# A change to a kernel

A Trainium2 kernel in raw Bass. Each change is traced through the code before it is run; then its result is given, and at the end why.

## The kernel

This version passes the check below. Parts that the changes do not touch are left out, as marked.

~~~python
import concourse.bass as bass
from concourse import mybir
from contextlib import ExitStack
F32 = mybir.dt.float32
BF16 = mybir.dt.bfloat16
F16 = mybir.dt.float16
ALU = mybir.AluOpType
ACT = mybir.ActivationFunctionType
AX = mybir.AxisListType
P = 128
C = 256
CK = C // P
CH = 512
TT = CH // P
HEADS, KVH, HD = 16, 4, 16
REP = HEADS // KVH
KW = KVH * HD
NE = 8
DI, DS, DTR = 512, 16, 16
# ... lines 20 to 31 left out
    def sb(self, name, shape, dtype=F32):
        return self.ctx.enter_context(self.nc.sbuf_tensor(f"{self.tag}_{name}", shape, dtype))
    def sem(self, name):
        self.sems.append(self.nc.alloc_semaphore(f"{self.tag}_{name}"))
        return self.sems[-1]
# ... lines 37 to 47 left out
def hold(eng, sem, value, passed):
    eng.wait_ge(sem, value)
    eng.sem_inc(passed, 1)
# ... lines 51 to 54 left out
def make_constants(nc, psum, ident, spread, unscale, expand, w_norm, wqT, wkT, e_norm, expT, exp_high, exp_low):
    with Phase(nc, "const") as ph:
        sb, sem = ph.sb, ph.sem
# ... lines 58 to 67 left out
        made, w_in, squares, sums, largest, roots, small = (sem(n) for n in
                                                            ("made", "w_in", "squares", "sums", "largest", "roots", "small"))
        we_in, e_squares, e_sums, e_largest, e_roots, e_small, e_high, e_low, e_out = (
            sem(n) for n in ("we_in", "e_squares", "e_sums", "e_largest", "e_roots", "e_small", "e_high", "e_low", "e_out"))
        with nc.Block() as block:
# ... lines 73 to 87 left out
            def _(pool):
                nc.gpsimd.memset(ident[:, :], 0.0).then_inc(made, 1)
                pool.wait_ge(made, 1)
                nc.gpsimd.affine_select(out=ident[:, :], in_=ident[:, :], compare_op=ALU.not_equal, fill=1.0,
                                        base=0, pattern=[[-1, P]], channel_multiplier=1).then_inc(made, 1)
                pool.wait_ge(made, 2)
# ... lines 94 to 123 left out
            def _(dve):
# ... lines 125 to 130 left out
                nc.vector.tensor_scalar(root[:, :], root[:, :], C ** 0.5 / FULL, 1e-15, ALU.mult, ALU.add).then_inc(small, 1)
# ... lines 132 to 145 left out
                nc.vector.tensor_scalar(roote[:, :], roote[:, :], 1.0 / FULL, 1e-15, ALU.mult, ALU.add).then_inc(e_small, 1)
# ... lines 147 to 158 left out
def ffn_in(nc, tag, psum, ident, spread, x, t_out, qp, kp, v_out, w_norm, wqT, wkT, wvT, B, S):
# ... lines 160 to 162 left out
    with Phase(nc, tag) as ph:
        sb, sem = ph.sb, ph.sem
# ... lines 165 to 182 left out
        dve_passed, sp_passed = sem("dve_passed"), sem("sp_passed")
# ... lines 184 to 195 left out
        with nc.Block() as block:
# ... lines 197 to 236 left out
            def _(dve):
                def statistics(i, par):
# ... lines 239 to 241 left out
                    hold(dve, stats, 2 * TT * i + TT, dve_passed)
# ... lines 243 to 245 left out
                    nc.vector.tensor_scalar(va[:, :], mv[:, :, 1], 1e-5, None, ALU.add).then_inc(small, 1)
# ... lines 247 to 251 left out
                    nc.vector.tensor_scalar(vc[:, :], vb[:, :], 1e-6, None, ALU.add).then_inc(small, 1)
# ... lines 253 to 284 left out
            def _(pe):
                pe.wait_ge(w_in, 64)
                def turn(i):
# ... lines 288 to 294 left out
                turn(0)
                def step(i, par, nxt, more):
# ... lines 297 to 303 left out
                    if nxt:
                        turn(i + 1)
# ... lines 306 to 346 left out
PARTS = 3 * HD
SROWS = PARTS + 2
ROWS = P // 2
ONE = 2.0 ** 15
VW = 32
NEG = -3.0e38
def attention(nc, tag, psum, ident, unscale, qp, kp, v_in, ao, B, S):
    NT_Q = S // P
    NQB = S // CH
    N = B * KVH
    NBUF = 3
    assert N > 1 and (N - 1) % NBUF == 0
# ... lines 359 to 361 left out
    for i in range(NT_Q):
        for c in range(0, i + 1, TT):
            w = min(TT, i + 1 - c) * P
            for pairs in ((0, 1), (1, 2)) if 2 * w > CH else ((0, 2),):
                pieces += [(i, c, w, pairs, hh) for hh in range(2)]
    NP = len(pieces)
# ... lines 368 to 375 left out
    HALF = NT_Q // 2
    MR = REP * HALF
    NP0 = sum(i < HALF for i, _, _, _, _ in pieces)
    s_half = next(s for s in range(NB) if blocks[s][0] == NQB // 2)
    D = max(1, s_half - 4)
    width = [CH - max(diag(s), 0) * P for s in range(NB)]
    def back_close(s):
        back = s - LAG - 1
        if back >= 0 and closes(back):
            return blocks[back][0]
        if back < 0 and closes(NB + back):
            return NQB - 1
        return None
    def spread(todo, steps, beside):
        work = [2 * (pieces[n][2] * (pieces[n][3][1] - pieces[n][3][0]) + 64) for n in todo[::2]]
        room = [7 * width[s] + 400 for s in steps]
        total, got, out = sum(work) + sum(beside[s] for s in steps), 0, []
        used = 0
        for k, s in enumerate(steps):
            used += beside[s]
            due = total * sum(room[:k + 1]) / sum(room)
            n = got
            while n < len(work) and used + work[n] <= due + 1:
                used += work[n]
                n += 1
            if s == steps[-1]:
                n = len(work)
            out.append(todo[2 * got:2 * n])
            got = n
        return out
    beside = [900 * (back_close(s) is not None) for s in range(NB)]
    steps = list(range(NB))
    turned = [0]
    for s in steps:
        turned.append(turned[-1] + 7 * width[s] + 400)
    PUTS = 16 * 4
    T = (NP - NP * turned[D] // turned[NB]) // 2 * 2
    assert NP0 + 4 < T < NP
    head = spread(list(range(T)), steps[D:], beside)
    tail = spread(list(range(T, NP)), steps[:D], beside)
    F0 = D + next(k for k, todo in enumerate(head) if NP0 - 1 in todo)
    TURN1, TURN0 = D, max(F0, D) + 1
    assert TURN0 + 1 < NB
    def share(s, last=False):
        return [("tail", n) for n in tail[s]] if s < D else [] if last else [("head", n) for n in head[s - D]]
    U = {}
    for when in ("first", "middle", "last"):
        uses = []
        for s in range(NB):
            uses += share(s, when == "last")
            qb = back_close(s)
            if qb is not None and not (when == "first" and s <= LAG):
                uses += [("out", qb)]
            uses += [("max", 1)] * (s == TURN1) + [("max", 0)] * (s == TURN0 and when != "last")
        U[when] = [("gap", 0)] * (-len(uses) % 3) + uses
    place = {when: {use: n for n, use in enumerate(U[when])} for when in U}
    turn_bank = lambda when, use: 5 + place[when][use] % 3
    def out_of(it, qb):
        return it - 1 if qb == NQB - 1 else it
    def used_before(when, it, use):
        n = place[when][use] - 3
        if n >= 0 and U[when][n][0] != "gap":
            return it, U[when][n]
        if when == "first":
            return None
        return it - 1, U["middle"][-3:][place[when][use] % 3]
    with Phase(nc, tag) as ph:
        sb, sem = ph.sb, ph.sem
        Q = [sb(f"q{p}", [P, 2, REP // 2, HALF * P], F16) for p in range(NBUF)]
        K = [sb(f"k{p}", [P, S], F16) for p in range(NBUF)]
        V = [sb(f"v{p}", [P, S // P, VW]) for p in range(NBUF)]
        E = sb("e", [P, PB, REP, CH])
# ... lines 448 to 467 stand in the diff
            if rounds > 0:
                with eng.Fori(0, rounds) as j:
                    for r in range(1, NBUF + 1):
                        step(j * NBUF + r, r % NBUF, "middle")
            for r in range(1, NBUF + 1):
                step(rounds * NBUF + r, r % NBUF, "last" if r == NBUF else "middle")
        with nc.Block() as block:
            @block.sync
            def _(sp):
                def load(it, par):
                    q, k, v = Q[par], K[par], V[par]
                    for hh in range(2):
                        at = hh * ROWS
                        for row, n in ((0, 2), (2 * HD, 1)):
                            src = qp[bass.ds(it * REP, REP), 0:n, :, :].rearrange("(r h) p d t -> h (p d) r t", h=2)[hh]
                            for g in range(2):
                                sp.dma_start(q[at + row:at + row + n * HD, g, :, :], src[:, :, g * HALF * P:(g + 1) * HALF * P]
                                             ).then_inc(loaded[par], 16)
                        for n, part in enumerate((0, 0, 1)):
                            sp.dma_start(k[at + n * HD:at + (n + 1) * HD, :],
                                         kp[bass.ds(it, 1), part, :, :].rearrange("o d t -> (o d) t")).then_inc(loaded[par], 16)
                    sp.dma_start(v[:, :, 0:HD], v_in[bass.ds(it // KVH * S, S), bass.ds(it % KVH * HD, HD)].rearrange("(n p) d -> p n d", p=P)
                                 ).then_inc(loaded[par], 16)
                def put_maxima(it, par, g):
                    for part in range(2):
                        sp.wait_ge((m_high, m_low)[part], 2 * it + g + 1)
                        for hh in range(2):
                            at = hh * ROWS + PARTS + part
                            sp.dma_start(Q[par][at:at + 1, g, :, :], m2[hh * MR // 2:(hh + 1) * MR // 2, part, :]).then_inc(m_in, 16)
                def more(it):
                    return not isinstance(it, int) or it + 2 < N
                def store(it, qb):
                    b, g = it // KVH, it % KVH
                    sp.wait_ge(normed, it * NQB + qb + 1)
# ... lines 502 to 508 stand in the diff
                def step(it, par, when):
                    if when != "first":
                        store(it - 1, NQB - 1)
                    if more(it):
                        if when != "first":
                            hold(sp, pv, PV0 + it * NB, sp_passed)
                        load(it + 2, (par + 2) % NBUF)
                    for s in range(NB):
                        if s == TURN1 + 1:
                            put_maxima(it, par, 1)
                        if s == TURN0 + 1 and when != "last":
                            put_maxima(it + 1, (par + 1) % NBUF, 0)
                        qb = back_close(s)
                        if qb is not None and qb < NQB - 1:
                            store(it, qb)
                phase_steps(sp, step)
                store(N - 1, NQB - 1)
                sp.wait_ge(stored, 16 * NQB * N)
                sp.wait_ge(m_in, PUTS * 2 * N)
                for p in range(NBUF):
                    sp.wait_ge(loaded[p], LOADS * len(range(p, N, NBUF)))
# ... lines 530 to 538 stand in the diff
                        if diag(s) >= 0:
                            off = diag(s) * P
                            hold(pool, e_ready, E0 + 2 * (it * NB + s + 1), pool_passed)
                            part = E[:, s % PB, :, off:off + P]
                            nc.gpsimd.affine_select(out=part, in_=part, compare_op=ALU.is_ge, fill=0.0, base=0,
                                                    pattern=[[0, REP], [1, P]], channel_multiplier=-1).then_inc(masked, 1)
                phase_steps(pool, step)
# ... lines 546 to 552 stand in the diff
                        pe.wait_ge(m_red, T)
                        return
                    at, (kind, n) = found
                    if kind == "tail":
                        pe.wait_ge(m_red, at * NP + n + 1)
                    elif kind == "head":
                        pe.wait_ge(m_red, (at + 1) * NP + n + 1)
                    elif kind == "out":
                        pe.wait_ge(normed, out_of(at, n) * NQB + n + 1)
                    elif kind == "max":
                        pe.wait_ge(m_high, 2 * (at + 1 - n) + n + 1)
                        pe.wait_ge(m_low, 2 * (at + 1 - n) + n + 1)
                def maximum(par, n, turn):
# ... lines 566 to 578 stand in the diff
                        if (kind, n) == ("head", 0):
                            pe.wait_ge(loaded[(par + 1) % NBUF], LOADS * ((it + 1) // NBUF + 1))
                        bank_is_free(when, it, (kind, n))
                        maximum(par if kind == "tail" else (par + 1) % NBUF, n, turn_bank(when, (kind, n)))
                def turn_maxima(it, g, turn):
                    hold(pe, n_max, 2 * it + g + 1, pe_passed)
                    nc.tensor.transpose(psum[0:MR, turn, 0:P], nm[:, :, :].rearrange("p h i -> p (h i)"), ident[:, :]).then_inc(mT_ps, 1)
                def weighted(it, par, s):
                    qb, kb = blocks[s]
                    off = max(diag(s), 0) * P
                    pe.wait_ge(e_ready, E0 + 2 * (it * NB + s + 1))
                    if diag(s) >= 0:
                        n_diag = sum(diag(z) >= 0 for z in range(s + 1))
                        pe.wait_ge(masked, it * NQB * TT + n_diag)
                    if kb == 0:
                        pe.wait_ge(o_sb, it * NQB + qb)
                    for h in range(REP):
                        ins = nc.tensor.matmul(psum[32 * h:32 * h + VW, BANK_O, off:CH], V[par][:, kb, :],
                                               E[:, s % PB, h, off:CH], start=kb == 0, stop=closes(s),
                                               tile_position=(0, 32 * h))
                    ins.then_inc(pv, 1)
                def turn_output(it, qb, turn):
                    pe.wait_ge(o_sb, it * NQB + qb + 1)
                    for t in range(TT):
                        ins = nc.tensor.transpose(psum[:, turn, t * P:(t + 1) * P], O[:, t * P:(t + 1) * P], ident[:, :])
                    ins.then_inc(oT_ps, 1)
                pe.wait_ge(loaded[0], LOADS)
                for n in range(T):
                    if n >= 3:
                        pe.wait_ge(m_red, n - 2)
                    maximum(0, n, 5 + n % 3)
                    if n == NP0 + 1:
                        turn_maxima(0, 0, BANK_O)
                def step(it, par, when):
                    q, k = Q[par], K[par]
                    last = (par + 2) % NBUF
                    for s in range(NB):
                        qb, kb = blocks[s]
                        off = max(diag(s), 0) * P
                        if s == 0:
                            pe.wait_ge(m_in, PUTS * (2 * it + 1))
                        if s == s_half:
                            pe.wait_ge(m_in, PUTS * (2 * it + 2))
                        def score(h):
                            if h % 2 == 0:
                                pe.wait_ge(e_ready, E0 + 2 * (it * NB + s) + h // 2 - 1)
                            at = slice(h % 2 * ROWS, h % 2 * ROWS + SROWS)
                            ins = nc.tensor.matmul(psum[:, h, off:CH], k[at, kb * P:(kb + 1) * P],
                                                   q[at, qb * CH // (HALF * P), h // 2, qb * CH % (HALF * P) + off:qb * CH % (HALF * P) + CH],
                                                   start=True, stop=True, tile_position=(h % 2 * ROWS, 0))
                            if h % 2:
                                ins.then_inc(s_ps, 1)
                        todo = share(s, when == "last")
                        half = len(todo) // 4 * 2
                        score(0)
                        score(1)
                        score(2)
                        score(3)
                        maxima(when, it, par, todo[:half])
                        if s >= LAG:
                            weighted(it, par, s - LAG)
                        elif when != "first":
                            weighted(it - 1, last, NB + s - LAG)
                        maxima(when, it, par, todo[half:])
                        out = back_close(s)
                        if out is not None and not (when == "first" and s <= LAG):
                            bank_is_free(when, it, ("out", out))
                            turn_output(out_of(it, out), out, turn_bank(when, ("out", out)))
                        if s == TURN1:
                            bank_is_free(when, it, ("max", 1))
                            turn_maxima(it, 1, turn_bank(when, ("max", 1)))
                        if s == TURN0 and when != "last":
                            bank_is_free(when, it, ("max", 0))
                            turn_maxima(it + 1, 0, turn_bank(when, ("max", 0)))
                phase_steps(pe, step)
                for s in range(NB - LAG, NB):
                    weighted(N - 1, (N - 1) % NBUF, s)
                pe.wait_ge(m_red, N * NP)
                pe.wait_ge(m_low, 2 * N)
                pe.wait_ge(normed, N * NQB - 1)
                turn_output(N - 1, NQB - 1, 5)
            @block.scalar
            def _(act):
                def split_high(it, g, turn):
                    act.wait_ge(mT_ps, 2 * it + g + 1)
                    act.wait_ge(m_in, PUTS * (2 * it + g))
                    nc.scalar.activation(m2[:, 0, :], psum[0:MR, turn, 0:P], ACT.Copy, scale=1.0 / ONE).then_inc(m_high, 1)
                act.sem_inc(e_ready, E0)
                split_high(0, 0, BANK_O)
                def step(it, par, when):
                    for s in range(NB):
                        off = max(diag(s), 0) * P
                        for hp in range(2):
                            act.wait_ge(s_ps, 2 * (it * NB + s) + hp + 1)
                            if hp == 0:
                                act.wait_ge(pv, PV0 + it * NB + s - PB + 1)
                            nc.scalar.activation(E[:, s % PB, 2 * hp:2 * hp + 2, off:CH], psum[:, 2 * hp:2 * hp + 2, off:CH],
                                                 ACT.Exp, scale=unscale[:, 0:1]).then_inc(e_ready, 1)
                        if s >= LAG and closes(s - LAG):
                            output(it, s - LAG)
                        elif s < LAG and closes(NB + s - LAG) and when != "first":
                            output(it - 1, NB + s - LAG)
                        if s == TURN1:
                            split_high(it, 1, turn_bank(when, ("max", 1)))
                        if s == TURN0 and when != "last":
                            split_high(it + 1, 0, turn_bank(when, ("max", 0)))
                def output(it, s):
                    qb = blocks[s][0]
                    act.wait_ge(pv, PV0 + it * NB + s + 1)
                    act.wait_ge(oT_ps, it * NQB + qb)
                    nc.scalar.activation(O[:, :], psum[:, BANK_O, :], ACT.Copy).then_inc(o_sb, 1)
                phase_steps(act, step)
                output(N - 1, NB - 1)
            @block.vector
            def _(dve):
                for p in range(NBUF):
                    nc.vector.memset(V[p][:, :, HD:VW], 0.0).then_inc(made, 1)
                    nc.vector.memset(K[p][:, :], ONE).then_inc(made, 1)
                dve.wait_ge(made, 2 * NBUF)
# ... lines 698 to 712 stand in the diff
                def negate(it, g):
                    dve.wait_ge(m_red, it * NP + (NP if g else NP0))
                    dve.wait_ge(mT_ps, 2 * it + g)
                    nc.vector.tensor_reduce(nm[:, :, :], mx[:, :, g, :, :], AX.X, ALU.max, negate=True).then_inc(n_max, 1)
                def split_low(it, g, turn):
                    dve.wait_ge(m_high, 2 * it + g + 1)
                    nc.vector.scalar_tensor_tensor(m2[:, 1, :], psum[0:MR, turn, 0:P], 1.0 / ONE, m2[:, 0, :], ALU.mult, ALU.subtract
                                                   ).then_inc(m_low, 1)
                def normalise(it, qb, turn):
                    dve.wait_ge(oT_ps, it * NQB + qb + 1)
                    o = psum[:, turn, :].rearrange("p (t h d) -> p t h d", t=TT, h=REP)
                    dve.wait_ge(normed, it * NQB + qb)
                    nc.vector.reciprocal(rec[:, :, :], o[:, :, :, HD]).then_inc(recip, 1)
                    dve.wait_ge(recip, it * NQB + qb + 2)
                    dve.wait_ge(stored, 16 * (it * NQB + qb))
                    nc.vector.tensor_tensor(on[:, :, :, :], o[:, :, :, 0:HD],
# ... lines 729 to 734 stand in the diff
                        negate(0, 0)
                    if n == NP0 + 4:
                        split_low(0, 0, BANK_O)
                def step(it, par, when):
                    for s in range(NB):
                        if s == TURN1 + 1:
                            split_low(it, 1, turn_bank(when, ("max", 1)))
                        if s == TURN0 + 1 and when != "last":
                            split_low(it + 1, 0, turn_bank(when, ("max", 0)))
                        for kind, n in share(s, when == "last"):
                            reduce(it if kind == "tail" else it + 1, n, turn_bank(when, (kind, n)))
                        out = back_close(s)
                        if out is not None and not (when == "first" and s <= LAG):
                            normalise(out_of(it, out), out, turn_bank(when, ("out", out)))
                        if s == D - 1:
                            negate(it, 1)
                        if s == F0 and when != "last":
                            negate(it + 1, 0)
                phase_steps(dve, step)
                normalise(N - 1, NQB - 1, 5)
def ffn_out(nc, tag, psum, ident, expand, ao, t_in, x, x_out, w_norm, woT, gateT, exp_high, exp_low, n_chunks):
    NP = NE // 2
    GATE = 14
    ADDED0 = 6
    with Phase(nc, tag) as ph:
        sb, sem = ph.sb, ph.sem
        aos = [sb(f"aos{p}", [P, TT, C]) for p in range(2)]
        ts = [sb(f"ts{p}", [P, TT, C]) for p in range(2)]
        xs = [sb(f"xs{p}", [P, TT, C]) for p in range(2)]
        h = [sb(f"h{p}", [P, TT, C]) for p in range(2)]
        un = sb("un", [P, TT, C])
        aT = sb("aT", [P, CK, CH])
        uT = sb("uT", [P, CK, CH])
        uh = [sb(f"uh{p}", [P, CK, CH], F16) for p in range(2)]
        ul = [sb(f"ul{p}", [P, CK, CH], F16) for p in range(2)]
        acc = sb("acc", [P, 2, C])
        res = [sb(f"res{p}", [P, TT, C]) for p in range(2)]
        sq = sb("sq", [P, C])
        ss, va, ri, rs = (sb(n, [P, TT]) for n in ("ss", "va", "ri", "rs"))
        lg, ex, sel = (sb(n, [P, TT, NE]) for n in ("lg", "ex", "sel"))
        comb = [sb(f"comb{p}", [P, TT, NE]) for p in range(2)]
        gt, ge, gl, gu, above = (sb(n, [P, TT, NE, NE]) for n in ("gt", "ge", "gl", "gu", "above"))
        best, rank, den, rden = sb("best", [P, TT]), sb("rank", [P, TT, NE]), sb("den", [P, TT]), sb("rden", [P, TT])
        dl = sb("dl", [P, TT, NE])
        lower = sb("lower", [P, TT, NE, NE])
        upper = sb("upper", [P, TT, NE, NE])
        wn = sb("wn", [P, CK])
        wo = sb("wo", [P, CK, C])
        wg = sb("wg", [P, CK, NE])
        eh, el = sb("eh", [P, CK, NE, C], F16), sb("el", [P, CK, NE, C], F16)
        w_in, we_in, ones, masks, sp_passed = sem("w_in"), sem("we_in"), sem("ones"), sem("masks"), sem("sp_passed")
        at_in, x_in = [sem("at_in_even"), sem("at_in_odd")], [sem("x_in_even"), sem("x_in_odd")]
        aT_ps, aT_sb, o_ps, h_ready = sem("aT_ps"), sem("aT_sb"), sem("o_ps"), sem("h_ready")
        squares, inv_var, roots, small = sem("squares"), sem("inv_var"), sem("roots"), sem("small")
        u_ready, uT_ps, uT_sb, l_ps = sem("u_ready"), sem("uT_ps"), sem("uT_sb"), sem("l_ps")
        u_high, u_low, wg_ready = sem("u_high"), sem("u_low"), sem("wg_ready")
        l_sb, gated, exps, comb_ready = sem("l_sb"), sem("gated"), sem("exps"), sem("comb_ready")
        e_ps, added, r_ready = sem("e_ps"), sem("added"), sem("r_ready")
        stored = [sem("stored_even"), sem("stored_odd")]
        BANK_A, BANK_O, BANK_L, BANKS_E = 0, 2, 2, (4, 5, 6, 7)
        def phase_steps(eng, step):
            if n_chunks > 2:
                with eng.Fori(0, n_chunks // 2 - 1) as j:
                    step(j * 2, 0, True, True)
                    step(j * 2 + 1, 1, True, True)
            step(n_chunks - 2, 0, True, False)
            step(n_chunks - 1, 1, False, False)
        with nc.Block() as block:
            @block.sync
            def _(sp):
# ... lines 805 to 818 left out
                def step(i, par, nxt, more):
                    if more:
                        hold(sp, aT_ps, i + 1, sp_passed)
                        hold(sp, h_ready, 2 * (i + 1), sp_passed)
# ... lines 823 to 831 left out
            def _(pool):
                pool.wait_ge(ones, 2)
                nc.gpsimd.affine_select(out=lower[:, :, :, :], in_=lower[:, :, :, :], compare_op=ALU.is_gt, fill=0.0, base=0,
                                        pattern=[[0, TT], [1, NE], [-1, NE]], channel_multiplier=0).then_inc(masks, 1)
                nc.gpsimd.affine_select(out=upper[:, :, :, :], in_=upper[:, :, :, :], compare_op=ALU.is_ge, fill=0.0, base=0,
                                        pattern=[[0, TT], [-1, NE], [1, NE]], channel_multiplier=0).then_inc(masks, 1)
                def split_low(i, par):
                    pool.wait_ge(u_high, i + 1)
                    if not (isinstance(i, int) and i < 2):
                        pool.wait_ge(e_ps, TT * NP * (i - 1))
# ... lines 842 to 848 left out
            def _(pe):
# ... lines 850 to 883 left out
                def experts(i, par, t, pairs):
# ... lines 885 to 887 left out
                    for e in pairs:
                        n = t * NP + e
                        pe.wait_ge(added, ADDED0 + TT * NE * i + 2 * (n - 3))
                        for k in range(CK):
                            for p, (u, w) in enumerate(((uh[par], eh), (uh[par], el), (ul[par], eh))):
# ... lines 893 to 900 left out
                def step(i, par, nxt, more):
                    if nxt:
                        turn_heads(i + 1, 1 - par)
                    experts(i, par, 0, range(NP))
                    if nxt:
                        project(i + 1)
                    experts(i, par, 1, range(NP))
                    experts(i, par, 2, range(NP))
                    if nxt:
                        turn_normed(i + 1)
                    experts(i, par, 3, range(NP // 2))
                    if nxt:
                        gate(i + 1, 1 - par)
                    experts(i, par, 3, range(NP // 2, NP))
                phase_steps(pe, step)
            @block.scalar
            def _(act):
                act.wait_ge(w_in, 48)
                def first(i, par):
# ... lines 920 to 936 left out
                    if not (isinstance(i, int) and i < 2):
                        act.wait_ge(e_ps, TT * NP * (i - 1))
# ... lines 939 to 948 left out
            def _(dve):
# ... lines 950 to 955 left out
                def join(i, par):
                    for n in range(2):
                        dve.wait_ge(o_ps, 2 * i + n + 1)
                        dve.wait_ge(at_in[par], 32 * (i // 2 + 1))
                        nc.vector.tensor_tensor(h[par][:, 2 * n:2 * n + 2, :],
                                                psum[:, BANK_O + n, :].rearrange("p (t c) -> p t c", t=2),
                                                ts[par][:, 2 * n:2 * n + 2, :], ALU.add).then_inc(h_ready, 1)
                def variances(i):
                    dve.wait_ge(squares, TT * (i + 1))
                    nc.vector.tensor_scalar(va[:, :], ss[:, :], 1.0 / C, 1e-6, ALU.mult, ALU.add).then_inc(small, 1)
# ... lines 966 to 975 left out
                def compare(i):
# ... lines 977 to 986 left out
                    did(nc.vector.tensor_tensor(ge[:, :, :, :], other, own, ALU.is_ge), i, 5)
                def choose(i, par):
                    did(nc.vector.tensor_tensor(gu[:, :, :, :], gt[:, :, :, :], upper[:, :, :, :], ALU.mult), i, 6)
                    did(nc.vector.tensor_tensor(gl[:, :, :, :], ge[:, :, :, :], lower[:, :, :, :], ALU.mult), i, 7)
                    did(nc.vector.tensor_tensor(above[:, :, :, :], gu[:, :, :, :], gl[:, :, :, :], ALU.add), i, 8)
# ... lines 992 to 998 left out
                    if not (isinstance(i, int) and i < 2):
                        dve.wait_ge(added, ADDED0 + TT * NE * (i - 1))
                    nc.vector.tensor_tensor(comb[par][:, :, :], lg[:, :, :], rden[:, :].unsqueeze(2).to_broadcast([P, TT, NE]),
                                            ALU.mult).then_inc(comb_ready, 1)
                def add_experts(i, par, t, those):
                    if t == 0:
                        dve.wait_ge(comb_ready, i + 1)
                    for e in those:
                        n = t * NE + e
                        if e % 2 == 0:
                            dve.wait_ge(e_ps, TT * NP * i + n // 2 + 1)
                        dve.wait_ge(added, ADDED0 + TT * NE * i + n)
                        so_far = h[par][:, t, :] if e == 0 else acc[:, (e - 1) % 2, :]
                        nc.vector.scalar_tensor_tensor(acc[:, e % 2, :], psum[:, BANKS_E[(n // 2) % 4], (e % 2) * C:(e % 2 + 1) * C],
                                                             comb[par][:, t, e:e + 1], so_far, ALU.mult, ALU.add).then_inc(added, 1)
                def finish(i, par, t):
                    dve.wait_ge(added, ADDED0 + TT * NE * i + (t + 1) * NE)
# ... lines 1016 to 1018 left out
                    nc.vector.scalar_tensor_tensor(res[par][:, t, :], acc[:, (NE - 1) % 2, :], 0.5, xs[par][:, t, :],
                                                   ALU.mult, ALU.add).then_inc(r_ready, 1)
                dve.sem_inc(added, ADDED0)
# ... lines 1022 to 1048 left out
def mamba_in(nc, tag, psum, ident, x, base, xp, zs, w_norm, b_norm, inT, B, S):
    NC = S // CH
    n_chunks = B * NC
    with Phase(nc, tag) as ph:
        sb, sem = ph.sb, ph.sem
# ... lines 1054 to 1074 left out
        dve_passed, sp_passed = sem("dve_passed"), sem("sp_passed")
# ... lines 1076 to 1084 left out
        X_BANKS, Z_BANKS = (2, 3), (4, 5)
# ... lines 1086 to 1093 left out
        with nc.Block() as block:
            @block.sync
            def _(sp):
                def load(i, par):
                    sp.dma_start(xs[par][:, :, :], rows(x, i)).then_inc(x_in[par], 16)
                def store_base(i, par):
                    sp.dma_start(rows(base, i), bs[par][:, :, :]).then_inc(b_stored[par], 16)
# ... lines 1101 to 1110 left out
                for b in range(B):
                    for at in (0, HALO + S):
                        sp.dma_start(xp[:, b, at:at + HALO].rearrange("(m p) t -> p m t", p=P), zero[:, :, :]).then_inc(zeroed, 16)
                def step(i, par, nxt, more):
# ... lines 1115 to 1119 left out
                    hold(sp, x_ready, READ0 + DM * (i + 1), sp_passed)
                    sp.dma_start(xp[:, bass.ds(i // NC, 1), bass.ds((i % NC) * CH + HALO, CH)]
                                 .rearrange("(m p) o t -> p m (o t)", p=P), xo[par][:, :, :]).then_inc(x_stored[par], 16)
                    hold(sp, z_ready, READ0 + DM * (i + 1), sp_passed)
# ... lines 1124 to 1132 left out
            def _(dve):
                nc.vector.memset(zero[:, :, :], 0.0).then_inc(zeroed, 1)
                nc.vector.memset(onesb[:, :], 1.0).then_inc(w_small, 1)
                def statistics(i, par):
# ... lines 1137 to 1139 left out
                    hold(dve, stats, 2 * TT * i + TT, dve_passed)
# ... lines 1141 to 1143 left out
                    nc.vector.tensor_scalar(va[:, :], mv[:, :, 1], 1e-5, None, ALU.add).then_inc(small, 1)
# ... lines 1145 to 1149 left out
                    nc.vector.tensor_scalar(vc[:, :], vb[:, :], 1e-5, None, ALU.add).then_inc(small, 1)
# ... lines 1151 to 1162 left out
                def add_base(i, par):
                    dve.wait_ge(b_stored[par], 16 * (i // 2))
                    nc.vector.tensor_tensor(bs[par][:, :, :], xs[par][:, :, :], sn[:, :, :], ALU.add).then_inc(b_ready, 1)
                def weights():
# ... lines 1167 to 1169 left out
                    nc.vector.tensor_scalar(root_w[:, :], root_w[:, :], 1.0 / FULL, 1e-15, ALU.mult, ALU.add).then_inc(w_small, 1)
# ... lines 1171 to 1182 left out
                def copy_x(i, par, m):
# ... lines 1184 to 1186 left out
                    nc.vector.tensor_scalar(xo[par][:, m, :], psum[:, X_BANKS[m % 2], :], uw[:, 0:1], beta[:, m:m + 1],
                                            ALU.mult, ALU.add).then_inc(x_ready, 1)
# ... lines 1189 to 1219 left out
            def _(pe):
# ... lines 1221 to 1231 left out
                def turn(i):
# ... lines 1233 to 1241 left out
                turn(0)
                def project(i, par, half, m):
                    bank, made = ((X_BANKS, x_ps), (Z_BANKS, z_ps))[half]
                    pe.wait_ge((x_ready, z_ready)[half], READ0 + DM * i + m - 1)
                    at = half * DI + m * P
                    for k in range(CK):
                        for p, (w, a) in enumerate(((wh, ah[par]), (wl, ah[par]), (wh, al[par]))):
                            ins = nc.tensor.matmul(psum[:, bank[m % 2], :], w[:, k, at:at + P], a[:, k, :],
                                                   start=k == 0 and p == 0, stop=k == CK - 1 and p == 2)
                    ins.then_inc(made, 1)
                def step(i, par, nxt, more):
                    pe.wait_ge(a_high, i + 1)
                    pe.wait_ge(a_low, i + 1)
                    for m in range(DM):
                        project(i, par, 0, m)
                        project(i, par, 1, m)
                        if nxt and m == 1:
                            turn(i + 1)
# ... lines 1260 to 1301 left out
def mamba_scans(nc, tag, psum, ident, xp, zs, y, yz, weights, B, S):
# ... lines 1303 to 1305 left out
    BC = 2 * DS
    UNIT = [(n, m) for n in range(DS) for m in range(DM)]
    NH, NCS = 4, 8
    POOL_N = (3, 6, 9, 12, 15)
    DVE_N = [n for n in range(DS) if n not in POOL_N]
# ... lines 1311 to 1320 left out
    def b_count(i, n):
        made = POOL_N if n in POOL_N else DVE_N
        return len(made) * i + sum(z <= n for z in made)
    def b_turn(par, n):
        made = POOL_N if n in POOL_N else DVE_N
        return (par * (len(made) % 2) + made.index(n)) % 2
    with Phase(nc, tag) as ph:
        sb, sem = ph.sb, ph.sem
# ... lines 1329 to 1353 left out
        sp_passed, pool_passed = sem("sp_passed"), sem("pool_passed")
        cw_in, made, a_exp, a_neg, diags = (sem(n) for n in ("cw_in", "made", "a_exp", "a_neg", "diags"))
# ... lines 1356 to 1366 left out
        NP = len(POOL_N)
# ... lines 1368 to 1385 left out
        with nc.Block() as block:
            @block.sync
            def _(sp):
                def load(i, rev):
                    at = place(i, rev)
                    sp.dma_start(win[:, :, :], xp[:, bass.ds(at // NC, 1), bass.ds((at % NC) * CH, WIN)]
                                 .rearrange("(m p) o t -> p m (o t)", p=P)).then_inc(win_in, 16)
                def store(i, rev):
                    hold(sp, y_read, DM * (i + 1), sp_passed)
                    sp.dma_start(cols((y, yz)[rev], place(i, rev)), yo[:, :, :]).then_inc(stored, 16)
                def store_bc(i, par):
                    hold(sp, xd_sb, i + 1, sp_passed)
                    sp.dma_start(bcd[par], xd[0:BC, :]).then_inc(bc_out, 16)
                def row_c(i, par, n):
                    if n == 0:
                        hold(sp, bc_out, 16 * (i + 1), sp_passed)
                    sp.dma_start(cs[:, n % NCS, :], bcd[par][DS + n:DS + n + 1, :].to_broadcast([P, CH])).then_inc(c_in[n % NCS], 16)
                def row_b(i, par, j):
                    sp.dma_start(bs[(par * (NP % 2) + j) % 2][:, :], bcd[par][POOL_N[j]:POOL_N[j] + 1, :].to_broadcast([P, CH])
                                 ).then_inc(b_in[(par * (NP % 2) + j) % 2], 16)
# ... lines 1406 to 1420 left out
                def step(i, par, first, opens, ends, way):
                    for n in range(DS):
                        if n == 0:
                            hold(sp, cv_ps, DM * (i + 2), sp_passed)
# ... lines 1425 to 1429 left out
                        if n == 5 and way(0):
                            hold(sp, stored, 16 * i, sp_passed)
# ... lines 1432 to 1434 left out
                        if n == SP_Y and way(0):
                            hold(sp, y_added, DM * (i - N + 1), sp_passed)
                            sp.dma_start(yi[:, :, :], cols(y, place(i + 1, True))).then_inc(y_in, 16)
                        hold(sp, hc_ready, 2 * (DS * i + n + 1), sp_passed)
                        row_c(*chunk_of(i, par, n + NCS))
                        if n in POOL_N:
                            hold(sp, pool_b, b_count(i, n), sp_passed)
                            j = POOL_N.index(n) + 2
                            row_b(*((i, par, j) if j < NP else (i + 1, 1 - par, j - NP)))
# ... lines 1444 to 1450 left out
                for p in range(2):
                    sp.wait_ge(b_in[p], 16 * len(range(p, NP * M + 2, 2)))
                sp.wait_ge(y_in, 16 * (N + 1))
            @block.gpsimd
            def _(pool):
                pool.wait_ge(made, 1)
                for part in range(3):
                    nc.gpsimd.affine_select(out=sel[:, :, :], in_=sel[:, :, :], compare_op=ALU.not_equal, fill=1.0,
                                            base=-part * BC, pattern=[[-1, DS], [0, P]], channel_multiplier=1).then_inc(made, 1)
                    pool.wait_ge(made, part + 2)
                def softplus(i, par):
                    hold(pool, logs, DM * (i + 1), pool_passed)
                    nc.gpsimd.dma_start(dt[par][:, :, :], sp1[:, :, :], accum_op=ALU.add).then_inc(dt_added, 16)
# ... lines 1464 to 1467 left out
                def times_b(i, par, n):
                    turn, j = b_turn(par, n), POOL_N.index(n)
                    pool.wait_ge(b_in[turn], 16 * ((NP * i + j) // 2 + 1))
                    pool.wait_ge(du_ready, i + 1)
                    nc.gpsimd.tensor_tensor(dbp[:, :, :], du[par][:, :, :], bs[turn][:, :].unsqueeze(1).to_broadcast([P, DM, CH]),
                                            ALU.mult).then_inc(pool_b, 1)
                def step(i, par, first, opens, ends, way):
                    for n in range(DS):
                        pool.wait_ge(c_in[n % NCS], 16 * (DS // NCS * i + n // NCS + 1))
                        for half in range(2):
                            pool.wait_ge(carried, 2 * (DS * i + n) + half + 1)
                            hh = h[n % NH][:, 2 * half:2 * half + 2, :]
                            nc.gpsimd.tensor_tensor(hh, hh, cs[:, n % NCS, :].unsqueeze(1).to_broadcast([P, 2, CH]), ALU.mult
# ... lines 1481 to 1489 left out
            def _(pe):
                pe.wait_ge(w_in[0], 96)
                pe.wait_ge(made, 4)
# ... lines 1493 to 1514 left out
                def dt_proj(i, m, rev, bank=BANK_X):
# ... lines 1516 to 1520 left out
                    nc.tensor.matmul(psum[:, bank, :], wt[rev][BC:BC + DTR, m * P:(m + 1) * P], xd[BC:BC + DTR, :],
                                     start=True, stop=True, tile_position=(BC, 0)).then_inc(dt_ps, 1)
# ... lines 1523 to 1590 left out
            def _(act):
# ... lines 1592 to 1654 left out
                def step(i, par, first, opens, ends, way):
                    for k, (n, m) in enumerate(UNIT):
# ... lines 1657 to 1691 left out
            def _(dve):
                nc.vector.memset(sel[:, :, :], 0.0).then_inc(made, 1)
# ... lines 1694 to 1737 left out
                nc.vector.tensor_tensor(dt[0][:, :, :], sp1[:, :, :], dt[0][:, :, :], ALU.add).then_inc(dt_ready, 1)
# ... lines 1739 to 1742 left out
                def step(i, par, first, opens, ends, way):
                    for k, (n, m) in enumerate(UNIT):
# ... lines 1745 to 1761 left out
                        nc.vector.tensor_tensor_scan(h[n % NH][:, m, flip], psum[:, BANK_A + k % 2, flip], made_b[:, m, flip],
                                                     state[:, n, m:m + 1], ALU.mult, ALU.add).then_inc(scanned, 1)
# ... lines 1764 to 1772 left out
def mamba_out_ffn_in(nc, tag, psum, ident, spread, y_in, base, outT, x_out, t_out, qp, kp, v_out, w_norm, wqT, wkT, wvT, B, S):
# ... lines 1774 to 1776 left out
    with Phase(nc, tag) as ph:
        sb, sem = ph.sb, ph.sem
# ... lines 1779 to 1800 left out
        dve_passed, sp_passed = sem("dve_passed"), sem("sp_passed")
# ... lines 1802 to 1813 left out
        with nc.Block() as block:
            @block.sync
            def _(sp):
                def load(i, par):
                    sp.dma_start(ys[par][:, :, :], cols(y_in, i)).then_inc(loaded[par], 16)
                    sp.dma_start(bs[par][:, :, :], rows(base, i)).then_inc(loaded[par], 16)
# ... lines 1820 to 1865 left out
            def _(dve):
                def join(i, par):
                    dve.wait_ge(loaded[par], 32 * (i // 2 + 1))
                    dve.wait_ge(x_stored[par], 16 * (i // 2))
                    for n in range(2):
                        dve.wait_ge(o_ps, 2 * i + n + 1)
                        nc.vector.tensor_tensor(xs[par][:, 2 * n:2 * n + 2, :], psum[:, 6 + n, :].rearrange("p (t c) -> p t c", t=2),
                                                bs[par][:, 2 * n:2 * n + 2, :], ALU.add).then_inc(joined, 1)
                def statistics(i, par):
# ... lines 1875 to 1877 left out
                    hold(dve, stats, 2 * TT * i + TT, dve_passed)
# ... lines 1879 to 1881 left out
                    nc.vector.tensor_scalar(va[:, :], mv[:, :, 1], 1e-5, None, ALU.add).then_inc(small, 1)
# ... lines 1883 to 1887 left out
                    nc.vector.tensor_scalar(vc[:, :], vb[:, :], 1e-6, None, ALU.add).then_inc(small, 1)
# ... lines 1889 to 1925 left out
            def _(pe):
# ... lines 1927 to 1936 left out
                def turn(i):
# ... lines 1938 to 1946 left out
                turn(0)
                pe.wait_ge(w_in, 64)
                def step(i, par, nxt, more):
# ... lines 1950 to 1958 left out
                    if nxt:
                        turn(i + 1)
# ... lines 1961 to 2001 left out
def macaron_block(nc, x, out, f, m, B, S):
    NT, N = B * S, B * S // CH
    scratch = lambda name, shape, dtype=F32: nc.dram_tensor(name, shape, dtype, kind="Internal").ap()
# ... lines 2005 to 2011 left out
    base = scratch("base", (NT, C))
    xp = scratch("xp", (DI, B, S + 2 * HALO))
    zs, y, yz = (scratch(n, (DI, NT)) for n in ("zs", "y", "yz"))
    with ExitStack() as ctx:
        psum = ctx.enter_context(nc.psum_tensor("psum", [P, 8, CH], F32))
# ... lines 2017 to 2026 left out
        mamba_in(nc, "mamba_in", psum, ident, x1, base, xp, zs, m["norm_w"], m["norm_b"], m["inT"], B, S)
        mamba_scans(nc, "scan", psum, ident, xp, zs, y, yz,
                    [[m[f"{n}_{d}"] for n in ("conv_w", "conv_b", "xprojT", "dtT", "dt_b", "a_log", "d")] for d in "fr"], B, S)
        mamba_out_ffn_in(nc, "mamba_out_ffn2_in", psum, ident, spread, yz, base, m["outT"], x2, t, qp, kp, v,
                         f["norm1"], f["wqT"], f["wkT"], f["wvT"], B, S)
        attend("ffn2", x2, out)
def kernel(**inputs):
# ... lines 2034 to 2056 left out
    for part, arrays in (("", data), ("f_", ffn), ("m_", mamba)):
        aps[part] = {k: nc.dram_tensor(f"in_{part}{k}", w.shape, mybir.dt.from_np(w.dtype), kind="ExternalInput").ap()
# ... lines 2059 to 2064 left out
~~~

## The check

Each version is built for the chip and then run in the instruction-level simulator with its race detector on. The run must end, and the outputs must be finite and agree with the reference within bounds. A version can fail by a data race, a semaphore race, a deadlock, NaN or inf, wrong values, a read of memory that it has not written, or a refusal by the build. The simulator fills memory that was never written with NaN and refuses most reads of bytes that still belong to an earlier tile.

## Change 1, to the kernel above

~~~diff
--- before.py
+++ after.py
@@ -448,20 +448,19 @@
         O = sb("o", [P, CH])
         on = sb("on", [P, TT, REP, HD])
         rec = sb("rec", [P, TT, REP])
-        mask = sb("mask", [P, P], BF16)
-        pick = sb("pick", [P, P], BF16)
+        mask = sb("mask", [P, CH])
         mx = sb("mx", [P, REP, 2, HALF, NQB])
         nm = sb("nm", [P, REP, HALF])
         m2 = sb("m2", [MR, 2, P], F16)
         made, loaded = sem("made"), [sem(f"loaded{p}") for p in range(NBUF)]
         m_ps, m_red, n_max, mT_ps = sem("m_ps"), sem("m_red"), sem("n_max"), sem("mT_ps")
         m_high, m_low, m_in = sem("m_high"), sem("m_low"), sem("m_in")
-        sp_passed, pool_passed, pe_passed = sem("sp_passed"), sem("pool_passed"), sem("pe_passed")
+        sp_passed, pool_passed, pe_passed, dve_passed = sem("sp_passed"), sem("pool_passed"), sem("pe_passed"), sem("dve_passed")
         s_ps, e_ready, masked, pv = sem("s_ps"), sem("e_ready"), sem("masked"), sem("pv")
         o_sb, oT_ps, recip, normed, stored = sem("o_sb"), sem("oT_ps"), sem("recip"), sem("normed"), sem("stored")
         BANK_O = 4
         LOADS = 16 * 15
-        N_MADE = 3 * NBUF + 2
+        N_MADE = 3 * NBUF + 1
         def phase_steps(eng, step):
             step(0, 0, "first")
             rounds = (N - 1) // NBUF - 1
@@ -502,7 +501,7 @@
                     sp.dma_start(ao[bass.ds(b * S + qb * CH, CH), bass.ds(g * REP * HD, REP * HD)]
                                  .rearrange("(t p) c -> p t c", p=P),
                                  on[:, :, :, :].rearrange("p t h d -> p t (h d)")).then_inc(stored, 16)
-                sp.wait_ge(made, N_MADE + 2)
+                sp.wait_ge(made, N_MADE + 1)
                 for it in range(NBUF - 1):
                     load(it, it)
                 put_maxima(0, 0, 0)
@@ -530,9 +529,7 @@
             @block.gpsimd
             def _(pool):
                 pool.wait_ge(made, N_MADE)
-                nc.gpsimd.affine_select(out=mask[:, :], in_=mask[:, :], compare_op=ALU.is_ge, fill=NEG, base=0,
-                                        pattern=[[-1, P]], channel_multiplier=1).then_inc(made, 1)
-                nc.gpsimd.affine_select(out=pick[:, :], in_=pick[:, :], compare_op=ALU.not_equal, fill=1.0, base=0,
+                nc.gpsimd.affine_select(out=mask[:, CH - P:CH], in_=mask[:, CH - P:CH], compare_op=ALU.is_ge, fill=NEG, base=0,
                                         pattern=[[-1, P]], channel_multiplier=1).then_inc(made, 1)
                 def step(it, par, when):
                     for s in range(NB):
@@ -546,7 +543,7 @@
             @block.tensor
             def _(pe):
                 pe.sem_inc(pv, PV0)
-                pe.wait_ge(made, N_MADE + 2)
+                pe.wait_ge(made, N_MADE + 1)
                 def bank_is_free(when, it, use):
                     found = used_before(when, it, use)
                     if found is None:
@@ -566,13 +563,10 @@
                     q, k = Q[par], K[par]
                     i, c, w, pairs, hh = pieces[n]
                     at = slice(hh * ROWS, hh * ROWS + PARTS)
-                    is_diag = c + TT > i
                     for j, pair in enumerate(range(*pairs)):
                         ins = nc.tensor.matmul(psum[:, turn, j * w:(j + 1) * w],
                                                q[at, i // HALF, pair, i % HALF * P:(i % HALF + 1) * P], k[at, c * P:c * P + w],
-                                               start=True, stop=not is_diag, tile_position=(hh * ROWS, 0))
-                        if is_diag:
-                            ins = nc.tensor.matmul(psum[:, turn, (j + 1) * w - P:(j + 1) * w], pick[:, :], mask[:, :], start=False, stop=True)
+                                               start=True, stop=True, tile_position=(hh * ROWS, 0))
                     ins.then_inc(m_ps, 1)
                 def maxima(when, it, par, todo):
                     for kind, n in todo:
@@ -698,15 +692,26 @@
                 for p in range(NBUF):
                     nc.vector.memset(V[p][:, :, HD:HD + 1], 1.0).then_inc(made, 1)
                 nc.vector.memset(mask[:, :], 0.0).then_inc(made, 1)
-                nc.vector.memset(pick[:, :], 0.0).then_inc(made, 1)
                 nc.vector.memset(mx[:, :, :, :, :], NEG).then_inc(recip, 1)
                 def reduce(it, n, turn):
                     i, c, w, pairs, hh = pieces[n]
-                    dve.wait_ge(m_ps, it * NP + n + 1)
                     if n == 0 and not (isinstance(it, int) and it == 0):
                         dve.wait_ge(n_max, 2 * it - 1)
                     if n == NP0:
                         dve.wait_ge(n_max, 2 * it)
+                    is_diag = c + TT > i
+                    if is_diag:
+                        hold(dve, m_ps, it * NP + n + 1, dve_passed)
+                    else:
+                        dve.wait_ge(m_ps, it * NP + n + 1)
+                    if is_diag:
+                        for j, pair in enumerate(range(*pairs)):
+                            at = mx[:, hh * 2 + pair, i // HALF, i % HALF, c // TT:c // TT + 1]
+                            masked_s = psum[:, turn, j * w:(j + 1) * w]
+                            ins = nc.vector.tensor_tensor_reduce(masked_s, masked_s, mask[:, CH - w:CH], 1.0, NEG,
+                                                                 ALU.add, ALU.max, at)
+                        ins.then_inc(m_red, 1)
+                        return
                     nc.vector.reduce_max(mx[:, hh * 2 + pairs[0]:hh * 2 + pairs[1], i // HALF, i % HALF, c // TT],
                                          psum[:, turn, 0:(pairs[1] - pairs[0]) * w].rearrange("p (h w) -> p h w", w=w),
                                          AX.X).then_inc(m_red, 1)
@@ -729,6 +734,7 @@
                                             rec[:, :, :].unsqueeze(3).to_broadcast([P, TT, REP, HD]), ALU.mult
                                             ).then_inc(normed, 1)
                 dve.wait_ge(recip, 1)
+                dve.wait_ge(made, N_MADE + 1)
                 for n in range(T):
                     reduce(0, n, 5 + n % 3)
                     if n == NP0 - 1:
~~~

### Trace

1. Hunks in order.
   - Allocation: `mask` goes from `[P, P]` BF16 to `[P, CH]` F32, `pick` goes, `dve_passed` is added, `N_MADE` becomes `3 * NBUF + 1`.
   - Sync: first wait is `N_MADE + 1`.
   - Pool: one `affine_select`, on `mask[:, CH - P:CH]`.
   - Tensor: first wait is `N_MADE + 1`; the `pick`/`mask` matmul in `maximum` goes, scores close with `stop=True`.
   - Vector: the `pick` memset goes; `reduce` reorders its waits and gains an in-place `tensor_tensor_reduce` in banks 5 to 7 for diagonal pieces.
   - Vector start: `dve.wait_ge(made, N_MADE + 1)`.

2. Count of `made`, NBUF = 3. Per p: the V zeros and K fill give 6 in all, then the V ones column gives 3, then mask gives 1. Total 10, and `N_MADE` = 3*3+1 = 10. The mx memset increments `recip`. Pool waits for 10, then its single select gives 11. Sync, tensor and vector wait for 11. Every DVE increment is issued before DVE waits for 11, and pool needs only those 10, so there is no cycle. All first 10 increments are from DVE and the eleventh follows pool's wait, so no wait can be met by the wrong increment.

3. Who writes the mask before it is read? DVE zeroes all 512 columns, pool rewrites 384 to 511 after `made` 10, DVE reads after 11. The head-of-kernel reduces stand after that wait. No column is unwritten.

4. Mask geometry. Select keeps where p - j >= 0 and puts NEG elsewhere, j being the column within the last 128. A piece has `w = min(TT, i+1-c)*P`. For i=0, c=0: w=128, slice `mask[:, 384:512]`, all triangle. For i=2: w=384, slice 128:512, 256 zero columns then the triangle. For i=5, c=4: w=256, slice 256:512. For i=7, c=4: w=512, the whole mask. The diagonal key block is i, the last in the piece each time, and queries are on partitions. The removed matmul put the same triangle at `(j + 1) * w - P`. The condition `c + TT > i` is the same text on DVE as it was on PE; i=7, c=0 gives 4>7 false, so `reduce_max` handles it.

5. Destination columns in mx. Old and remaining form: `hh*2+pairs[0]:hh*2+pairs[1]`. New: `hh * 2 + pair` with `c // TT:c // TT + 1`, shape [P,1]. For i=1, w=256, pairs (0,2): j=0 reads psum 0:256, j=1 reads 256:512, targets hh*2 and hh*2+1. For i=2, pairs (1,2): j=0 reads 0:384 and targets hh*2+1. These match where `maximum` wrote with `j * w`.

6. Is the new instruction legal? in0 is PSUM fp32, in1 is SBUF fp32, so only one tensor input is from PSUM. The Trainium skill's PSUM page permits VectorE to write PSUM with 4-byte types, which F32 is. Accumulator output goes to SBUF F32. Both tensor inputs start at partition 0. NEG = -3.0e38 fits fp32. The positional order (out, in0, in1, scale, scalar, op0, op1, accumulator) is taken from the call; the Trainium skill does not give the builder's signature, so this is a residual risk.

7. Values. Kept scores have 0 added and are multiplied by 1.0: unchanged. Masked ones become about -3e38 plus a score, finite. The start value NEG cannot win, as each row keeps its own diagonal key. The maximum equals the old one.

8. Does the in-place write race with PE? Bank reuse goes through `bank_is_free`, which waits `m_red` at*NP+n+1, or `pe.wait_ge(m_red, n - 2)` in the prologue. For n=3 it waits for 1, which is piece 0 on bank 5. With two DVE instructions in a piece only the last increments `m_red`. Could the first still be writing? The PSUM page calls the VectorE queue strict FIFO, and the VectorE page describes the pipe emptying before the next op; the waiter sees the later op's completion, which implies the earlier has completed in this one in-order pipe. The same-engine stale-read warning concerns a consumer with no wait; here `negate` waits on `m_red` and PE waits on it too.

9. Same-engine neighbours. The two instructions of one piece touch disjoint psum columns and disjoint mx elements and only read mask. The next DVE use of that bank follows a fresh `m_ps`, which PE raises after its own `m_red` wait. The in-place output covers exactly its input with the same pattern, so no shifted overlap occurs.

10. mx reuse with waits moved. n=0 waits `n_max` 2*it-1. For it=1 that is 1, the increment of `negate(0, 0)`, issued in the prologue at n=NP0-1. For a middle it=5 it is 9, from `negate(5-1, 0)`, the ninth. n=NP0 waits 2*it: for it=1, 2, from `negate(0, 1)` at s=D-1, before any head piece at s>=D. Both waits stand before the diagonal branch, so the early `return` does not skip them. The first mx write follows `recip` 1, the memset.

11. Does `negate` still cover every write? `negate(0, 0)` waits `m_red` NP0, and each piece still gives exactly one increment on either branch: `ins.then_inc(m_red, 1)` or the `reduce_max`. For the last iteration, tail pieces keep the same count, and PE's final `m_red` N*NP is reached.

12. `hold` adds `sem_inc(dve_passed, 1)`; nobody waits on it, so it blocks nothing. It is made by `sem(...)` in the same Phase as `sp_passed`, a name that both other phases and this one already share. The Phase clearing lines are left out.

13. PE side. Without the second matmul every score matmul has `start=True, stop=True`. For two pairs in one bank the second start clears bits only, and no later accumulation needs them. `m_ps` is still raised by the piece's last matmul. `pick` has no remaining use. ACT reads other banks, or turn banks for maxima; PE frees those only after `m_high` and `m_low`.

14. Space: mask and pick held 512 bytes a partition, mask now 2048, growth 1536 bytes. S and PB are not printed, so the total cannot be formed; the growth is small.

15. Weighing: no certain fault is found. The riskiest new access is DVE's in-place PSUM write, closed by `pe.wait_ge(m_red, ...)` before bank reuse and by the `m_ps` hold before it. What remains is builder acceptance of the new call, and the checker's view of the unincremented first instruction in two-pair pieces. The forecast is a pass.

Verdict before the run: it passes the check (chance of passing: 77 in 100).

### Result

The version passed the check. It also gave the right result on a Trainium2 chip.

## Why change 1 passed

A near version failed with a data race:

~~~text
RaceCondition: Single-core race (core 0)
WRITE(ffn1_att_added) without proper synchronization with prior op WRITE(ffn1_att_added) which is DVE instruction #414, but this WRITE is only synchronized with DVE instructions through #413.
[cut]
~~~

From that version to this one:

~~~diff
--- before.py
+++ after.py
@@ -450,5 +450,4 @@
         rec = sb("rec", [P, TT, REP])
         mask = sb("mask", [P, CH])
-        added = sb("added", [P, CH])
         mx = sb("mx", [P, REP, 2, HALF, NQB])
         nm = sb("nm", [P, REP, HALF])
@@ -709,5 +708,6 @@
                         for j, pair in enumerate(range(*pairs)):
                             at = mx[:, hh * 2 + pair, i // HALF, i % HALF, c // TT:c // TT + 1]
-                            ins = nc.vector.tensor_tensor_reduce(added[:, 0:w], psum[:, turn, j * w:(j + 1) * w], mask[:, CH - w:CH], 1.0, NEG,
+                            masked_s = psum[:, turn, j * w:(j + 1) * w]
+                            ins = nc.vector.tensor_tensor_reduce(masked_s, masked_s, mask[:, CH - w:CH], 1.0, NEG,
                                                                  ALU.add, ALU.max, at)
                         ins.then_inc(m_red, 1)
~~~

The change could most easily have broken at the full-width output that `tensor_tensor_reduce` must write besides its maximum `at`. Here that output is `masked_s = psum[:, turn, j * w:(j + 1) * w]`, the instruction's own input range. In a two-pair piece with w=256 the two writes cover columns 0:256 and 256:512, so they never meet. A later piece in the same bank is written only after `bank_is_free`, or after `pe.wait_ge(m_red, n - 2)` in the prologue, and DVE then waits on `m_ps` for it.

The near version wrote every such output to `added[:, 0:w]`, one SBUF scratch shared by both pairs and all pieces. Its message names a DVE write of `added` not ordered after DVE instruction #414, with synchronization only through #413. Nothing between the two instructions of one piece waits for the first scratch write. The likely pair is two successive diagonal instructions, either inside one piece or across pieces; the message does not say which. The line pair that differs removes the shared destination.

The deciding rule comes from the message: program order on DVE does not count as synchronization between two writes of the same bytes. The VectorE skill page similarly warns that its pipeline drain is no visibility fence, though its measurements concern reads after writes.

The trace in hindsight. The forecast was right. Step 9 decided it: "disjoint psum columns and disjoint mx elements", with bank reuse behind `m_ps` and `m_red`.

Step 8 is partly wrong: "`bank_is_free`, which waits `m_red` at*NP+n+1" holds only for a "tail" use. A "head" use waits `(at + 1) * NP + n + 1`, "out" waits on `normed`, and "max" on `m_high` and `m_low`. Step 9 is too narrow in the same way: "The next DVE use of that bank follows a fresh `m_ps`" holds only when that use is a score piece. `normalise` waits on `oT_ps` and `split_low` on `m_high`; PE still waits for the earlier use before it writes the bank.

The passing result settles step 6's doubt about the builder accepting the call, and the doubt about the first instruction without an increment as far as the checker goes. The correct chip result supports that run. The other numbers recount correctly: `made` 10 and 11, `n_max` 9 for it=5, and 1536 bytes of growth.

To carry over. When a Vector reduction with a mandatory elementwise output replaces a plain reduction, check where that output lands: a scratch shared by successive instructions needs a wait or an explicit drain between them, while each instruction's own PSUM input range, where as here no other instruction touches it before the bank is reused, needs only the existing bank-reuse waits.
